# A change to a kernel

A Trainium2 kernel in raw Bass. Each change is traced through the code before it is run; then its result is given, and at the end why.

## The inputs

From the reference program:

~~~python
kernel_name = 'mk_conv_seq_d4_conv_nhwc384_r4_611aa4'
~~~

The reference program's inputs, by name, type and shape:

~~~text
x: float32 [4, 32, 32, 96]
L0_conv_sin: float32 [32, 32, 8]
L0_conv_cos: float32 [32, 32, 8]
L0_conv_mask: float32 [12, 1024, 1024]
L0_conv_pos_w: float32 [3, 3, 1, 96]
L0_conv_pos_b: float32 [96]
L0_conv_ln1_g: float32 [96]
L0_conv_ln1_b: float32 [96]
L0_conv_q_w: float32 [96, 96]
L0_conv_q_b: float32 [96]
L0_conv_k_w: float32 [96, 96]
L0_conv_k_b: float32 [96]
L0_conv_v_w: float32 [96, 96]
L0_conv_v_b: float32 [96]
L0_conv_lepe_w: float32 [5, 5, 1, 96]
L0_conv_lepe_b: float32 [96]
L0_conv_out_w: float32 [96, 96]
L0_conv_out_b: float32 [96]
L0_conv_ln2_g: float32 [96]
L0_conv_ln2_b: float32 [96]
L0_conv_fc1_w: float32 [96, 384]
L0_conv_fc1_b: float32 [384]
L0_conv_fc2_w: float32 [384, 96]
L0_conv_fc2_b: float32 [96]
L0_conv_dw_w: float32 [3, 3, 1, 384]
L0_conv_dw_b: float32 [384]
L1_conv_ln_g: float32 [96]
L1_conv_ln_b: float32 [96]
L1_conv_w_in: float32 [384, 96]
L1_conv_w_out: float32 [96, 192]
L1_conv_f_wih_fw: float32 [288, 192]
L1_conv_f_whh_fw: float32 [288, 96]
L1_conv_f_bih_fw: float32 [288]
L1_conv_f_bhh_fw: float32 [288]
L1_conv_f_wih_rv: float32 [288, 192]
L1_conv_f_whh_rv: float32 [288, 96]
L1_conv_f_bih_rv: float32 [288]
L1_conv_f_bhh_rv: float32 [288]
L1_conv_b_wih_fw: float32 [288, 192]
L1_conv_b_whh_fw: float32 [288, 96]
L1_conv_b_bih_fw: float32 [288]
L1_conv_b_bhh_fw: float32 [288]
L1_conv_b_wih_rv: float32 [288, 192]
L1_conv_b_whh_rv: float32 [288, 96]
L1_conv_b_bih_rv: float32 [288]
L1_conv_b_bhh_rv: float32 [288]
L2_conv_n1_g: float32 [96]
L2_conv_n1_b: float32 [96]
L2_conv_w_in: float32 [96, 192]
L2_conv_b_in: float32 [192]
L2_conv_k_conv: float32 [3, 3, 1, 192]
L2_conv_on_g: float32 [192]
L2_conv_on_b: float32 [192]
L2_conv_w_out: float32 [192, 96]
L2_conv_b_out: float32 [96]
L2_conv_n2_g: float32 [96]
L2_conv_n2_b: float32 [96]
L2_conv_w1: float32 [96, 384]
L2_conv_b1: float32 [384]
L2_conv_w2: float32 [384, 96]
L2_conv_b2: float32 [96]
L3_conv_n1_g: float32 [96]
L3_conv_n1_b: float32 [96]
L3_conv_w_in: float32 [96, 192]
L3_conv_b_in: float32 [192]
L3_conv_k_conv: float32 [3, 3, 1, 192]
L3_conv_on_g: float32 [192]
L3_conv_on_b: float32 [192]
L3_conv_w_out: float32 [192, 96]
L3_conv_b_out: float32 [96]
L3_conv_n2_g: float32 [96]
L3_conv_n2_b: float32 [96]
L3_conv_w1: float32 [96, 384]
L3_conv_b1: float32 [384]
L3_conv_w2: float32 [384, 96]
L3_conv_b2: float32 [96]
~~~

## The kernel

This version passes the check below. Parts that the changes do not touch are left out, as marked.

~~~python
import concourse.bass as bass
from concourse import mybir
from concourse.alu_op_type import AluOpType as ALU
from contextlib import ExitStack, contextmanager
F = mybir.dt.float32
BF = mybir.dt.bfloat16
H16 = mybir.dt.float16
ACT = mybir.ActivationFunctionType
AX = mybir.AxisListType
NB = 4
HH = 32
L = HH * HH
N = NB * L
C = 96
# ... lines 15 to 18 left out
BANK = 512
def cols(b):
    return slice(b * L, (b + 1) * L)
# ... lines 22 to 62 left out
def border(padded, width):
    _, _, rows, columns = padded.shape
    inner = slice(width, rows - width)
    return [padded[:, :, 0:width, :], padded[:, :, rows - width:rows, :],
            padded[:, :, inner, 0:width], padded[:, :, inner, columns - width:columns]]
def layernorm(nc, tag, srcs, dsts, gains, biases, means, eps, beside=None):
# ... lines 69 to 71 left out
    with ExitStack() as ctx:
# ... lines 73 to 76 left out
        mean = [ctx.enter_context(nc.psum_tensor(f"{tag}_mean{i}", [C, L], F)) for i in range(2)]
        var = ctx.enter_context(nc.psum_tensor(f"{tag}_var", [tiles, BANK], F))
        mean_ok, centered, squared, squares_used, dev_ok, inv_ok, spread_ok, scaled, done = map(
# ... lines 80 to 145 left out
def project(nc, tag, sources, weight, tiles, rows, finish, engine):
    ring = 4
    with ExitStack() as ctx:
        product = [ctx.enter_context(nc.psum_tensor(f"{tag}_product{k}", [128, L], F)) for k in range(ring)]
# ... lines 150 to 172 left out
def depthwise(nc, tag, jobs, size, on_tensor, batch=tuple(range(NB))):
    work = [(k, b, half) for k in range(len(jobs)) for b in batch for half in range(2)]
    own, shared = work[:len(work) - on_tensor], work[len(work) - on_tensor:]
# ... lines 176 to 178 left out
    with ExitStack() as ctx:
        sem = lambda name: ctx.enter_context(semaphore(nc, f"{tag}_{name}"))
        tap_done, ident_ok, diag_ok, summed, taken = map(sem, ("tap_done", "ident", "diag", "summed", "taken"))
        ident = ctx.enter_context(nc.sbuf_tensor(f"{tag}_ident", [P, P], F))
        diag = {k: ctx.enter_context(nc.sbuf_tensor(f"{tag}_diag{k}", [P, T_, P], F)) for k in diag_jobs}
        out_ps = [ctx.enter_context(nc.psum_tensor(f"{tag}_sum{i}", [P, BANK], F)) for i in range(8)]
        block = ctx.enter_context(nc.Block())
        HALF = HH // 2
        part = lambda t, b, rows: t[:, cols(b)].rearrange("p (y x) -> p y x", y=HH)[:, 0:rows]
# ... lines 188 to 194 left out
        def _(act):
            act.wait_ge(ident_ok, 2)
            for k in diag_jobs:
                for tap in range(T_):
                    act.activation(diag[k][:, tap, :], ident[:, :], ACT.Identity,
                                   scale=jobs[k][1][:, tap:tap + 1]).then_inc(diag_ok, 1)
# ... lines 201 to 224 left out
        def _(ve):
            done = 0
            for k in range(len(jobs)):
                padded, taps, bias, addend, out = jobs[k]
                images = [(b, HALF * sum((k, b, half) in own for half in range(2))) for b in batch]
                images = [(b, rows) for b, rows in images if rows]
                for tap in range(T_):
                    dy, dx = tap // size, tap % size
                    for b, rows in images:
                        window = padded[:, b, dy:dy + rows, dx:dx + HH]
                        dst = part(out, b, rows)
# ... lines 236 to 239 left out
                        elif tap == 0:
                            ve.scalar_tensor_tensor(dst, window, taps[:, 0:1], part(addend, b, rows), ALU.mult,
                                                    ALU.add).then_inc(tap_done, 1)
                        else:
                            ve.wait_ge(tap_done, done - len(images) + 1)
                            ve.scalar_tensor_tensor(dst, window, taps[:, tap:tap + 1], dst, ALU.mult,
                                                    ALU.add).then_inc(tap_done, 1)
                        done += 1
                if bias is not None and addend is not None:
                    for b, rows in images:
                        ve.wait_ge(tap_done, done - len(images) + 1)
                        dst = part(out, b, rows)
                        ve.tensor_scalar(dst, dst, bias, None, ALU.add).then_inc(tap_done, 1)
                        done += 1
ND = 4
SCANS = ('f_fw', 'b_rv', 'f_rv', 'b_fw')
NG = 3
T = 16
NC = L // T
GC = 2 * NB
PRODUCTS = ((0, 0), (0, 1), (1, 0), (1, 1), (0, 2), (2, 0))
GATE_ROWS = (C, C + 2)
def gate_tiles(nc, ctx):
    sb = lambda n, shape, dt=F: ctx.enter_context(nc.sbuf_tensor("g_" + n, shape, dt, side="right"))
    return dict(w_out=sb("w_out", [C, 2, C]), w_in=sb("w_in", [C, 4 * C]),
                wi=sb("wi", [C + 2, 2, 3, ND * NG, 128], BF), wp=sb("wp", [C + 1, 2, ND * NG, 128], H16),
                unscale=sb("unscale", [C, 2]))
def gate_loads(nc, ctx, d, gates):
    raw = lambda n, rows: ctx.enter_context(nc.sbuf_tensor("g_" + n, [rows, ND * NG, C], F))
    gates.update(wih=[raw(f"wih{k}", GATE_ROWS[k]) for k in range(2)], whh=raw("whh", C + 1),
                 loaded=ctx.enter_context(semaphore(nc, "g_loaded")))
    return [(gates["wih"][0][:, :, :], d["L1_wih"][0:C]), (gates["wih"][1][:, :, :], d["L1_wih"][C:2 * C + 2]),
            (gates["whh"][:, :, :], d["L1_whh"]), (gates["w_in"][:, :], d["L1_w_in"]),
            (gates["w_out"][:, :, :], d["L1_w_out"].rearrange("(s p) c -> p s c", p=C))]
GATE_LOADS = 5
def down_and_gates(nc, tag, x, h, w, gates):
# ... lines 276 to 278 left out
    wi, wp, unscale, wih, whh = (gates[n] for n in ("wi", "wp", "unscale", "wih", "whh"))
    recycle(nc)
    with ExitStack() as c:
        tmp = lambda n, s, dt=F: c.enter_context(nc.sbuf_tensor("g_" + n, s, dt))
        sem = lambda n: c.enter_context(semaphore(nc, f"g_{n}"))
        rests = [tmp(f"rest{k}", [K[k], ND * NG, C]) for k in range(2)]
        ident, ones, row_max, largest = tmp("ident", [C + 1, C + 1]), tmp("ones", [1, C + 2]), \
            tmp("row_max", [C + 1, 1]), tmp("largest", [1, 1])
        power, scale, negated = tmp("power", [C + 2, 1], I32), tmp("scale", [C + 2, 1], I32), tmp("negated", [C + 2, 1])
        ring = 3
        product = [c.enter_context(nc.psum_tensor(f"{tag}_product{k}", [C, L], F)) for k in range(ring)]
        in_row, everywhere = (c.enter_context(nc.psum_tensor(f"g_{n}", s, F))
                              for n, s in (("in_row", [1, BANK]), ("everywhere", [C + 2, BANK])))
        ready, taken = sem("down_ready"), sem("down_taken")
        ident_ok, absolute, step, turned, sent, high = map(sem, ("ident_ok", "absolute", "step", "turned", "sent", "high"))
        part0, rest0, part1 = map(sem, ("wi_part0", "wi_rest0", "wi_part1"))
# ... lines 295 to 297 left out
        def _(po):
# ... lines 299 to 304 left out
            po.memset(wp[:, :, :, C:128], 0.0)
        @block.scalar
        def _(act):
            act.wait_ge(gates["loaded"], 16 * GATE_LOADS)
            act.activation(magnitude, whole, ACT.Abs).then_inc(absolute, 1)
            act.wait_ge(step, 8)
            act.activation(wp[:, 0, :, 0:C], whole, ACT.Copy).then_inc(high, 1)
# ... lines 312 to 339 left out
        def _(ve):
# ... lines 341 to 354 left out
            ve.tensor_scalar(scale[:, :], power[:, :], -1.0, (254 + 14) * E23, ALU.mult,
# ... lines 356 to 360 left out
            by = scale[:, :].bitcast(F)
            ve.tensor_scalar(negated[:, :], by, -1.0, None, ALU.mult).then_inc(step, 1)
            ve.wait_ge(step, 7)
            of_gate = lambda t: t.rearrange("p (d g) c -> p d g c", g=NG)
            keep_way, update = of_gate(whole), of_gate(whole)[:, :, 1, :]
            ve.tensor_scalar(keep_way[:, :, 0, :], keep_way[:, :, 0, :], by[0:C + 1], None, ALU.mult)
            ve.tensor_scalar(keep_way[:, :, 2, :], keep_way[:, :, 2, :], by[0:C + 1], None, ALU.mult)
            ve.tensor_scalar(update, update, negated[0:C + 1, :], None, ALU.mult).then_inc(step, 1)
# ... lines 369 to 374 left out
            add(1)
            ve.wait_ge(high, 1)
            ve.tensor_tensor(wp[:, 1, :, 0:C], whole, wp[:, 0, :, 0:C], ALU.subtract)
            for k in range(2):
                ve.wait_ge(part0, k + 1)
                ve.tensor_tensor(rests[k][:, :, :], wih[k][:, :, :], wi[0:K[k], k, 0, :, 0:C],
                                 ALU.subtract).then_inc(rest0, 1)
            add(2)
            for k in range(2):
                ve.wait_ge(part1, k + 1)
                ve.tensor_tensor(wi[0:K[k], k, 2, :, 0:C], rests[k][:, :, :], wi[0:K[k], k, 1, :, 0:C], ALU.subtract)
            add(3)
def gru_phase(nc, inner, Y, wi, wp, unscale):
    with ExitStack() as c:
        def sb(n, s, d=F): return c.enter_context(nc.sbuf_tensor("g_" + n, s, d))
# ... lines 390 to 406 stand in the diff
                   for uk, t in n_bank.items()}
        column = lambda u, t: t if u == 0 else T - 1 - t
        def projections(pe, chunk, items):
            k = chunk % 2
            for d, g, half, i in items:
                u, K, (px, pw) = d // 2, (96, 98)[half], PRODUCTS[i]
                at = T + chunk * T if u == 0 else L - chunk * T
                o = n_terms[u, k][:, (d % 2) * NB:(d % 2 + 1) * NB, 2, :] if g == 2 else \
                    zr_bank[u, k][:, 1 - g, d % 2, :, 0:T]
                x = inner[0:K, half, px, :, at:at + T]
                first = d % 2 == 0 and half == 0 and g != 1 and i == 0
                pe.matmul(o, wi[0:K, half, pw, d * NG + g, :], x, start=first, stop=False, skip_group_check=True)
        items = [(d, g, half, i) for d in range(ND) for g in range(NG) for half in range(2)
                 for i in range(len(PRODUCTS))]
        @block.tensor
        def _(pe):
            pe.wait_ge(init, 4)
            projections(pe, 0, items)
            for s in range(L):
                chunk, t = divmod(s, T)
# ... lines 427 to 449 stand in the diff
                                    items[q * len(items) // (2 * T):(q + 1) * len(items) // (2 * T)])
        @block.vector
        def _(ve):
            for u in range(2):
                ve.memset(gates[u][:, :, :], 0.0).then_inc(init, 1)
                ve.wait_ge(init, 2 * u + 1)
                ve.memset(gates[u][:, :, 2:3], 1.0)
                ve.memset(hp[u][0:96, :, :], 0.0)
                ve.memset(hp[u][96:97, :, 1], 1.0)
                ve.memset(hp[u][96:97, :, 0], 0.0)
                ve.memset(hs[u][:, :, :, :], 0.0).then_inc(init, 1)
            ve.wait_ge(init, 4)
# ... lines 462 to 475 stand in the diff
                ve.wait_ge(n_and_zh[u], 2 * s + 2)
                keep = flat(gates[u][:, :, 0:6:3])
                ve.tensor_tensor_scan(flat(hp[u][0:C]), keep, flat(e1[u][:, :, :]), 0.0, ALU.mult,
                                      ALU.subtract).then_inc(h1_ok[u], 1)
                ve.tensor_tensor_scan(flat(hs[u][:, t % 2]), keep, flat(e1[u][:, :, :]), 0.0, ALU.mult,
                                      ALU.subtract).then_inc(h_ok[u], 1)
            def low_part(u, t, s):
                ve.wait_ge(h_ok[u], s + 1)
                ve.tensor_tensor(hp[u][0:C, :, 0], hs[u][:, t % 2, :, 1], hp[u][0:C, :, 1],
                                 ALU.subtract).then_inc(h2_ok[u], 1)
            for s in range(L):
                chunk, t = divmod(s, T)
                k = chunk % 2
                before_n(0, k, t, s)
                z_times_h(0, t, s)
                new_h(0, t, s)
                before_n(1, k, t, s)
                low_part(0, t, s)
                z_times_h(1, t, s)
                new_h(1, t, s)
                low_part(1, t, s)
        @block.scalar
        def _(act):
            to_gate, to_tanh = act.alloc_register("g_to_gate"), act.alloc_register("g_to_tanh")
            act.reg_load(to_gate, unscale[0:1, 0:1].bitcast(mybir.dt.int32))
            act.reg_load(to_tanh, unscale[0:1, 1:2].bitcast(mybir.dt.int32))
            act.preload_act_table(ACT.Sigmoid)
            for s in range(L):
# ... lines 504 to 515 stand in the diff
            yv = Y[:, :, :].rearrange("p d (b t) -> p d b t", b=NB)
            for s in range(L):
                for u in range(2):
                    po.wait_ge(h_ok[u], s + 1)
                    if u:
                        po.sem_inc(seen, 1)
# ... lines 522 to 528 stand in the diff
LAG = 2
BESIDE = (0, 1, 2, 3)
OTHER_TAPS = [tap for tap in range(25) if tap != 12]
def attention(nc, mask, q_rows, k_rows, v_tokens, o_parts, vpad, lepe, lepe_w):
    with ExitStack() as ctx:
        sb = lambda name, shape, dt=F: ctx.enter_context(nc.sbuf_tensor("a_" + name, shape, dt))
        sem = lambda name: ctx.enter_context(semaphore(nc, "a_" + name))
        masks = [[sb(f"mask{i}{c}", [128, L]) for c in range(4)] for i in range(2)]
        qs = [sb(f"q{i}", [KR, BANK], BF) for i in range(2)]
        ks = [sb(f"k{i}", [KR, L], BF) for i in range(2)]
        vs = [sb(f"v{i}", [128, 8, 32]) for i in range(2)]
        negated = [sb(f"negated{i}", [128, L]) for i in range(4)]
        negmax = [sb(f"negmax{i}", [128, 1]) for i in range(4)]
        probs = [sb(f"probs{i}", [128, L]) for i in range(2)]
        probs_t = [sb(f"probs_t{i}", [128, 8, BANK]) for i in range(2)]
# ... lines 544 to 547 left out
        scores = [ctx.enter_context(nc.psum_tensor(f"a_scores{i}", [128, L], F)) for i in range(2)]
        turned = [ctx.enter_context(nc.psum_tensor(f"a_turned{i}", [128, 4, 128], F)) for i in range(3)]
        o_ps = ctx.enter_context(nc.psum_tensor("a_o", [128, BANK], F))
# ... lines 551 to 570 left out
        def _(sp):
            sp.wait_ge(cleared, 4)
            def body(h, first, last):
                for half in range(2):
                    for b in range(NB):
                        p = b % 2
                        g = h * GROUPS_PER_HEAD + half * NB + b
                        if not (first and half == 0 and b < 2):
                            sp.wait_ge(scored, 4 * (g - 1))
                        one = slice(h, h + 1) if isinstance(h, int) else bass.ds(h, 1)
# ... lines 581 to 583 left out
                        if not (first and half == 0 and b < 3):
# ... lines 585 to 587 left out
                            gone = one if (b == 3 or half == 1) else (slice(h - 1, h) if isinstance(h, int)
# ... lines 589 to 603 left out
        def _(po):
# ... lines 605 to 628 left out
            def body(h, first, last):
                for half in range(2):
                    for b in range(NB):
                        g = h * GROUPS_PER_HEAD + half * NB + b
                        if not (first and half == 0 and b < 2):
# ... lines 634 to 636 left out
                        po.sem_inc(v_may, 1)
                        po.wait_ge(convolved, done(g))
                        po.tensor_copy(vs[b % 2][:, :, 0:8], head).then_inc(v_ok, 1)
                        if b == 1 and not (half == 0 and first) and not (last and half == 1):
# ... lines 641 to 657 left out
        def _(pe):
# ... lines 659 to 671 left out
            def values(g, p, part, guard):
                if part == 0:
# ... lines 674 to 676 left out
                if guard and part == 0:
                    pe.wait_ge(o_taken, g)
                for j in range(4):
                    kt = 4 * part + j
                    mm = pe.matmul(o_ps[32 * j:32 * j + 32, :], vs[p][:, kt, :], probs_t[p][:, kt, :],
                                   start=(part == 0), stop=(part == 1), tile_position=(0, 32 * j))
                if part == 1:
# ... lines 684 to 694 left out
            def body(h, first, last):
                for m, gi, c in chunk_steps():
                    n = h * CHUNKS_PER_HEAD + m
                    g = h * GROUPS_PER_HEAD + gi
                    if first and m == 0:
                        score(0, 0, 0, 0, 0, False)
                    if not (last and m == CHUNKS_PER_HEAD - 1):
                        ga = gi + (c == 3)
                        score(n + 1, (c + 1) % 4, ga % 2, h * GROUPS_PER_HEAD + ga, m + 1, not (first and m < 1))
                    if not (first and m == 0):
                        turn(n - 1, (m - 1) % CHUNKS_PER_HEAD, first and m < 3, first and m < 2)
                    if c == 2 and not (first and gi == 0):
                        values(g - 1, (gi - 1) % 2, 0, not (first and gi < 2))
                    if c == 0 and not (first and gi < 2):
# ... lines 709 to 715 left out
        def copy_turned(eng, half, n, m, g, gi, first):
            eng.wait_ge(turned_ok[half], n + 1)
            if m % 4 == 0 and not (first and gi < 2):
# ... lines 719 to 726 left out
        def _(ve):
            def body(h, first, last):
                for m, gi, c in chunk_steps():
# ... lines 730 to 735 left out
                    if not (first and m < 4):
                        ve.wait_ge(expd, n - 3)
                    ve.sem_inc(max_may, 1)
                    ve.tensor_tensor_reduce(out=negated[m % 4][:, :], in0=scores[m % 2][:, :],
                                            in1=masks[half][c][:, :], scale=-1.0, scalar=3.0e38, op0=ALU.add,
                                            op1=ALU.min, accum_out=negmax[m % 4][:, :]).then_inc(maxed, 1)
                    if not (first and m < LAG):
                        copy_turned(ve, 0, n - LAG, (m - LAG) % CHUNKS_PER_HEAD,
                                    h * GROUPS_PER_HEAD + (m - LAG) // 4, ((m - LAG) // 4) % GROUPS_PER_HEAD, first)
# ... lines 745 to 749 left out
        def _(act):
# ... lines 751 to 755 left out
            def body(h, first, last):
                for m, gi, c in chunk_steps():
# ... lines 758 to 760 left out
                    if not (first and m < 2):
                        act.wait_ge(turned_ok[1], n - 1)
                    act.activation(probs[m % 2][:, :], negated[m % 4][:, :], ACT.Exp, bias=negmax[m % 4][:, :],
                                   scale=-1.0).then_inc(expd, 1)
                    if not (first and m == 0):
                        copy_turned(act, 1, n - 1, (m - 1) % 32, h * GROUPS_PER_HEAD + (m - 1) // 4,
                                    ((m - 1) // 4) % GROUPS_PER_HEAD, first)
                    if c == 1 and not (first and gi < 2):
                        take_o(g - 2, (gi - 2) % GROUPS_PER_HEAD, not (first and gi < 4))
# ... lines 770 to 774 left out
def bass_program(nc, d):
    RETIRED.clear()
    q_rows = nc.dram_tensor("q_rows", [NB, NH, 9 * HD, L], BF, kind="Internal").ap()
    k_rows = nc.dram_tensor("k_rows", [NB, NH, 9 * HD, L], BF, kind="Internal").ap()
    o_parts = nc.dram_tensor("o_parts", [NH, 2, NB, 4, 9, BANK], F, kind="Internal").ap()
    with ExitStack() as ctx:
        x = ctx.enter_context(nc.sbuf_tensor("x", [C, N], F))
        eps5 = ctx.enter_context(nc.sbuf_tensor("eps5", [C, 1], F))
        eps6 = ctx.enter_context(nc.sbuf_tensor("eps6", [C, 1], F))
# ... lines 784 to 803 left out
        with ExitStack() as gates_ctx:
            gates = retention_block(nc, d, x, v, vector_pairs, mean96, eps6, q_rows, k_rows, o_parts, gates_ctx)
            gru_block(nc, x, v, mean96, eps5, gates)
# ... lines 807 to 820 left out
def packed_vectors(nc, ctx, d):
    out, pairs = {}, []
    for table, names, rows in (("channel_vectors", CHANNEL_VECTORS, C), ("hidden_vectors", HIDDEN_VECTORS, 128)):
        t = ctx.enter_context(nc.sbuf_tensor(table, [rows, sum(tiles for _, tiles in names)], F))
        at = 0
        for name, tiles in names:
            out[name] = t[:, at:at + tiles]
            at += tiles
# ... lines 829 to 831 left out
    sb = lambda name, shape: ctx.enter_context(nc.sbuf_tensor(f"{tag}_{name}", shape, F))
# ... lines 833 to 838 left out
def feed_forward(nc, d, x, xn, w, gates):
    tag = "m0"
    recycle(nc)
    with ExitStack() as ctx:
        sb = lambda name, shape, dt=F: ctx.enter_context(nc.sbuf_tensor(f"{tag}_{name}", shape, dt))
        loads = gate_loads(nc, ctx, d, gates)
        h = [sb(f"h{f}", [128, N]) for f in range(FT)]
        with ExitStack() as c2:
            pad = [c2.enter_context(nc.sbuf_tensor(f"{tag}_pad{f}", [128, NB, HH + 2, HH + 2], F)) for f in range(FT)]
            clear(nc, tag, [strip for p in pad for strip in border(p, 1)], loads, gates["loaded"])
# ... lines 849 to 859 left out
        down_and_gates(nc, tag + "_down", x, h, w, gates)
def rows_and_values(nc, v, xn, weights, vw, tables, rows, vt, vpad, lepe, lepe_w):
    jobs = [(b, side) for b in range(NB) for side in "qk"]
    with ExitStack() as c:
        sb = lambda name, shape, dt=F: c.enter_context(nc.sbuf_tensor("r_" + name, shape, dt))
        sem = lambda name: c.enter_context(semaphore(nc, "r_" + name))
        parts = {side: sb(side + "_parts", [C, 3, N], BF) for side in "qk"}
        turned = [sb(f"turned{i}", [C, 2, L]) for i in range(4)]
        product = [c.enter_context(nc.psum_tensor(f"r_product{i}", [C, L], F)) for i in range(3)]
        tokens = [c.enter_context(nc.psum_tensor(f"r_tokens{i}", [128, 4, 128], F)) for i in range(2)]
        rows_ready, values_ready, tokens_ready = sem("rows_ready"), sem("values_ready"), sem("tokens_ready")
        rotated, values_taken, tokens_taken = sem("rotated"), sem("values_taken"), sem("tokens_taken")
        summed, part0, rest0, part1, part2, sent = map(sem, ("summed", "part0", "rest0", "part1", "part2", "sent"))
        block = c.enter_context(nc.Block())
        piece = lambda n, p: parts[jobs[n][1]][:, p, cols(jobs[n][0])]
# ... lines 875 to 923 left out
        def _(act):
# ... lines 925 to 927 left out
            def centre(b):
                act.wait_ge(values_taken, b + 1)
                act.activation(lepe[:, cols(b)].rearrange("c (y x) -> c y x", y=HH), vpad[:, b, 2:2 + HH, 2:2 + HH],
                               ACT.Identity, bias=v["L0_lepe_b"][:, :], scale=lepe_w[:, 12:13])
# ... lines 932 to 955 left out
        def _(sp):
            for n, (b, side) in enumerate(jobs):
                sp.wait_ge(part2, n + 1)
                pairing = rows[side][b].rearrange("h (c i j) t -> (h c) i j t", i=3, j=3)
                for other in range(3):
                    dst = pairing[:, :, other] if side == "q" else pairing[:, other]
                    sp.dma_start(dst, parts[side][:, :, cols(b)]).then_inc(sent, 16)
            sp.wait_ge(sent, 16 * 3 * len(jobs))
def retention_block(nc, d, x, v, vector_pairs, mean96, eps6, q_rows, k_rows, o_parts, gates_ctx):
    with ExitStack() as outer:
# ... lines 966 to 973 left out
        with ExitStack() as ctx:
# ... lines 975 to 983 left out
            pairs += [(vw[0:C, :], d["L0_v_w"]), (vw[C:C + 1, :], d["L0_v_b"].rearrange("(o c) -> o c", o=1)),
                      (pos_w[:, :], d["L0_pos_w"]), (lepe_w[:, :], d["L0_lepe_w"])] + [
                          (trig[n][:, :], d["L0_" + n].unsqueeze(0).broadcast_to([NH, HD, L])) for n in trig]
# ... lines 987 to 1011 left out
        gates = gate_tiles(nc, gates_ctx)
        recycle(nc)
        with ExitStack() as ctx:
            sb = lambda name, shape, dt=F: ctx.enter_context(nc.sbuf_tensor("o_" + name, shape, dt))
            sem = lambda name: ctx.enter_context(semaphore(nc, "o_" + name))
            part = [sb(f"part{i}", [C, 4, 2, BANK]) for i in range(3)]
# ... lines 1018 to 1020 left out
            inverse = [ctx.enter_context(nc.psum_tensor(f"o_inverse{i}", [C, L], F)) for i in range(2)]
            loaded = [sem(f"loaded{i}") for i in range(3)]
            norm_in, head_ok, halved, summed, pairs_ok, inv_ok, spread_ok, normed, added = map(
# ... lines 1024 to 1026 left out
            def _(sp):
                for b in range(NB):
                    if b == 3:
                        sp.wait_ge(summed, 1)
                    for half in range(2):
                        for j in range(4):
                            sp.dma_start(part[b % 3][:, j, half, :], o_parts[:, half, b, j, 0:8, :]
# ... lines 1034 to 1061 left out
            def _(ve):
# ... lines 1063 to 1068 left out
                for b in range(NB):
                    p, o = part[b % 3], total[b % 2][:, :, :]
# ... lines 1071 to 1081 left out
        with ExitStack() as ctx:
# ... lines 1083 to 1089 left out
            feed_forward(nc, d, x, xn, mlp_w, gates)
    return gates
def project_and_split(nc, xn, w_in, y, z, inner):
    with ExitStack() as ctx:
        sem = lambda name: ctx.enter_context(semaphore(nc, "s_" + name))
        product = [ctx.enter_context(nc.psum_tensor(f"s_in_product{m}", [C, L], F)) for m in range(4)]
        ready, part0, rest0, part1, gated = map(sem, ("in_ready", "part0", "rest0", "part1", "gated"))
        block = ctx.enter_context(nc.Block())
        parts = lambda h, b: [inner[0:C, h, p, b, T:T + L] for p in range(3)]
# ... lines 1099 to 1109 left out
        def _(act):
            for b in range(NB):
                for h in range(2):
                    act.wait_ge(ready, 4 * b + h + 1)
                    act.activation(parts(h, b)[0], product[h][:, :], ACT.Copy).then_inc(part0, 1)
                for h in range(2):
                    act.wait_ge(rest0, 2 * b + h + 1)
                    act.activation(parts(h, b)[1], y[:, h, cols(b)], ACT.Copy).then_inc(part1, 1)
# ... lines 1118 to 1121 left out
        def _(ve):
            for b in range(NB):
                for h in range(2):
                    ve.wait_ge(part0, 2 * b + h + 1)
                    ve.tensor_tensor(y[:, h, cols(b)], product[h][:, :], parts(h, b)[0],
                                     ALU.subtract).then_inc(rest0, 1)
                for h in range(2):
                    ve.wait_ge(part1, 2 * b + h + 1)
                    ve.tensor_tensor(parts(h, b)[2], y[:, h, cols(b)], parts(h, b)[1], ALU.subtract)
def gru_block(nc, x, v, mean96, eps5, gates):
    with ExitStack() as outer:
        z = outer.enter_context(nc.sbuf_tensor("s_z", [C, 2, N], F))
        with ExitStack() as mid:
            y = mid.enter_context(nc.sbuf_tensor("s_y", [C, ND, N], F))
            with nc.sbuf_tensor("s_inner", [C + 2, 2, 3, NB, L + 2 * T], BF) as inner:
                xn = y[:, 2, :]
                def borders(po):
                    po.memset(inner[0:C, :, :, :, 0:T], 0.0)
                    po.memset(inner[0:C, :, :, :, L + T:L + 2 * T], 0.0)
# ... lines 1141 to 1144 left out
                project_and_split(nc, xn, gates["w_in"], y, z, inner)
                gru_phase(nc, inner, y, gates["wi"], gates["wp"], gates["unscale"])
            with ExitStack() as ctx:
# ... lines 1148 to 1150 left out
                pair = ((0, 3), (2, 1))
                @block.vector
                def _(ve):
                    for i in range(2 * NB):
                        a, b = pair[i // NB]
                        ve.tensor_tensor(y[:, a, cols(i % NB)], y[:, a, cols(i % NB)], y[:, b, cols(i % NB)],
                                         ALU.add).then_inc(added, 1)
                    for i in range(2 * NB):
                        ve.wait_ge(gated, i + 1)
                        zi = z[:, i // NB, cols(i % NB)]
                        ve.tensor_tensor(zi, zi, y[:, pair[i // NB][1], cols(i % NB)], ALU.mult)
                @block.scalar
                def _(act):
                    for i in range(2 * NB):
                        a, b = pair[i // NB]
                        act.wait_ge(added, i + 1)
                        act.activation(y[:, b, cols(i % NB)], y[:, a, cols(i % NB)], ACT.Silu).then_inc(gated, 1)
        w_out = gates["w_out"]
# ... lines 1169 to 1176 left out
def ema_weights(nc, ctx, d, layer, v):
    t_ = layer.lower()
    sb = lambda name, shape: ctx.enter_context(nc.sbuf_tensor(f"{t_}_{name}", shape, F))
# ... lines 1180 to 1182 left out
    w.update(raw=raw, w_in=sb("w_in_g", [C, 2 * C]), w_out=sb("w_out_g", [C, 2, C + 1]), w1=sb("w1_g", [C, FFN]),
# ... lines 1184 to 1191 left out
def ema_prepare(nc, ctx, layers):
    recycle(nc)
    sb = lambda name, shape, dt=F: ctx.enter_context(nc.sbuf_tensor("e_" + name, shape, dt))
# ... lines 1195 to 1198 left out
    with ExitStack() as c:
        tmp = lambda name, shape, dt=F: c.enter_context(nc.sbuf_tensor("e_" + name, shape, dt))
# ... lines 1201 to 1203 left out
        folded = c.enter_context(nc.psum_tensor("e_folded", [128, 2, 6], F))
        centred = c.enter_context(nc.psum_tensor("e_centred", [C + 1, 2, 2], F))
        filled, set_up, scanned, paired, bias_ok, plain_ok, centred_ok, scaled, summed, meaned, chosen_ok = map(
# ... lines 1207 to 1235 left out
        def _(act):
            act.wait_ge(set_up, 1)
            act.wait_ge(filled, 7)
            for part in PARTS:
                rows = slice(part, part + 32)
                act.activation(chosen[rows, :], ident[rows, part:part + TURNS], ACT.Copy).then_inc(chosen_ok, 1)
            act.wait_ge(chosen_ok, len(PARTS))
            act.activation(spread[:, :, :], chosen[:, :].unsqueeze(2).broadcast_to([128, TURNS, 128]), ACT.Copy)
        @block.tensor
        def _(pe):
            for i, w in enumerate(layers):
                raw, to = w["raw"], folded[:, i, :]
                for f in range(FT):
                    pe.matmul(to[:, 3 + f:4 + f], raw["w1"][:, f * 128:(f + 1) * 128], w["n2_b"],
                              start=(i == 0 and f == 0), stop=True, skip_group_check=True)
                for m in range(2):
                    pe.matmul(to[0:C, m:m + 1], raw["w_in"][:, m * C:(m + 1) * C], w["n1_b"], start=False, stop=True,
                              skip_group_check=True)
                for s in range(2):
                    mm = pe.matmul(to[0:C, 2:3], raw["w_out"][:, s, :], w["on_b"][:, s:s + 1], start=False,
                                   stop=(s == 1), skip_group_check=True)
# ... lines 1257 to 1259 left out
            for i, w in enumerate(layers):
                mm = pe.matmul(centred[:, i, :], centre[:, :], w["plain"][:, :], start=(i == 0), stop=True,
                               skip_group_check=True)
# ... lines 1263 to 1309 left out
def ema_layers(nc, layers, x, out, matrices):
# ... lines 1311 to 1313 left out
    own = lambda i: slice((i % NB) * L, (i % NB + 1) * L)
    part = lambda i, h: slice((i % NB) * L + h * BANK, (i % NB) * L + (h + 1) * BANK)
    bank = lambda h: slice(h * BANK, (h + 1) * BANK)
    R = C + 1
    with ExitStack() as c:
        sb = lambda name, shape, dt=F: c.enter_context(nc.sbuf_tensor("e_" + name, shape, dt))
# ... lines 1320 to 1330 left out
        mix = [c.enter_context(nc.psum_tensor(f"e_mix{i}", [128, L], F)) for i in range(2)]
        turn = [c.enter_context(nc.psum_tensor(f"e_turn{i}", [128, BANK], F)) for i in range(2)]
        ring = [c.enter_context(nc.psum_tensor(f"e_ring{i}", [128, BANK], F)) for i in range(2)]
        f_centred, f_var, f_spread, in_ready = map(sem, ("f_centred", "f_var", "f_spread", "in_ready"))
        m_var, m_spread, up_ready, down_ready = map(sem, ("m_var", "m_spread", "up_ready", "down_ready"))
        turned, mixed, e_var, e_spread, out_ready, whole = map(
            sem, ("turned", "mixed", "e_var", "e_spread", "out_ready", "whole"))
        f_squared, f_copied, f_rooted, padded, turn_taken = map(
            sem, ("f_squared", "f_copied", "f_rooted", "padded", "turn_taken"))
        e_squared, e_copied, e_rooted, m_squared, m_rooted, gelu_ok, unloaded = map(
            sem, ("e_squared", "e_copied", "e_rooted", "m_squared", "m_rooted", "gelu_ok", "unloaded"))
        f_inverted, f_normed, tapped, token_centred, e_inverted, e_normed, e_added, m_inverted, m_normed, m_added = map(
            sem, ("f_inverted", "f_normed", "tapped", "token_centred", "e_inverted", "e_normed", "e_added",
                  "m_inverted", "m_normed", "m_added"))
        f_split, m_split, e_split = map(sem, ("f_split", "m_split", "e_split"))
# ... lines 1346 to 1357 left out
        def _(sp):
            for i in range(NB, ITEMS):
                sp.wait_ge(unloaded, 2 * (i - NB + 1))
                sp.dma_start(out[:, own(i)], x[:, own(i)]).then_inc(stored, 16)
            sp.wait_ge(stored, 16 * NB)
        @block.tensor
        def _(pe):
# ... lines 1365 to 1371 left out
            def spread_half(to, h, parts, done):
                for j in range(4):
                    mm = pe.matmul(to[:, j * 128:(j + 1) * 128], spread[:, 4 * h + j, :], parts[:, :],
                                   start=(j == 0), stop=True, skip_group_check=True)
                mm.then_inc(done, 1)
            def turn_pairs(e, pairs):
                for p in pairs:
                    if p >= 2:
                        pe.wait_ge(turn_taken, TURNS * e + p - 1)
                    for s in range(2):
                        j = (2 * p + s) % TURNS
                        for m in range(2):
                            t = local[e % 2][:, m, :]
                            tile = t[:, j * 128:(j + 1) * 128] if p < TURNS // 2 else t[:, j:L:TURNS]
                            at = (2 * s + m) * C
                            mm = pe.transpose(turn[p % 2][:, at:at + C], tile, ident[0:C, 0:C])
                    mm.then_inc(turned, 1)
            def mix_tile(m):
                w = slice(m * C, (m + 1) * C)
                for j in range(TURNS):
                    pe.matmul(mix[m][0:C, j * 128:(j + 1) * 128], tokens[:, j, w], along_rows[:, :],
                              start=(j % 4 == 0), stop=False, skip_group_check=True)
                for j in range(TURNS):
                    for h in range(2):
                        mm = pe.matmul(mix[m][0:C, h * BANK + j:(h + 1) * BANK:TURNS], tokens[:, TURNS + j, w],
                                       along_columns[:, h * 64:(h + 1) * 64], start=False, stop=(j == TURNS - 1),
                                       skip_group_check=True)
                mm.then_inc(mixed, 1)
            def project_in(f, h):
                for m in range(2):
# ... lines 1402 to 1405 left out
                    pe.matmul(ring[m][0:C, :], weights(f)["w_in"][:, m * C:(m + 1) * C], f_xn[:, bank(h)],
                              start=True, stop=True).then_inc(in_ready, 1)
            def project_up(m, units):
                for u in units:
# ... lines 1410 to 1414 left out
                    pe.matmul(ring[u % 2][:, :], weights(m)["w1"][:, f * 128:(f + 1) * 128], m_xn[:, bank(h)],
                              start=True, stop=True).then_inc(up_ready, 1)
            def project_down(m, h):
                pe.wait_ge(gelu_ok, 2 * FT * m + 5 + h)
                for t in range(FT):
                    mm = pe.matmul(ring[h][0:R, :], weights(m)["w2"][:, t, :], hidden[:, t, bank(h)],
                                   start=(t == 0), stop=(t == FT - 1))
                mm.then_inc(down_ready, 1)
            for k in slots:
                f, v, e, m, g = stages(k)
                if f is not None and f < NB:
                    if k >= 3:
                        pe.wait_ge(e_copied, 2 * (k - 3) + 1)
                    for h in range(2):
                        pe.matmul(mix[0][0:R, bank(h)], centre[:, :], x[:, part(f, h)], start=True,
# ... lines 1430 to 1514 left out
        def _(act):
# ... lines 1516 to 1543 left out
            for k in slots:
                f, v, e, m, g = stages(k)
                if f is not None:
                    if f < NB:
                        act.wait_ge(f_centred, 2 * (f + 1))
                        act.activation(f_squares[:, :], mix[0][0:C, :], ACT.Square).then_inc(f_squared, 1)
                        act.activation(res[:, own(f)], mix[0][0:R, :], ACT.Copy).then_inc(f_copied, 1)
                    else:
                        act.wait_ge(m_added, 2 * (f - NB + 1))
                        act.activation(f_squares[:, :], res[0:C, own(f)], ACT.Square).then_inc(f_squared, 1)
                if e is not None:
                    take_turns(e, range(0, 2))
                if g is not None:
                    for h in range(2):
                        act.wait_ge(whole, 2 * (g - NB) + h + 1)
                        act.activation(x[:, part(g, h)], ring[h][0:C, :], ACT.Copy).then_inc(unloaded, 1)
                if m is not None:
                    act.wait_ge(e_added, 2 * (m + 1))
                    act.activation(m_squares[:, :], res[0:C, own(m)], ACT.Square).then_inc(m_squared, 1)
# ... lines 1563 to 1588 left out
        def _(ve):
# ... lines 1590 to 1600 left out
            def invert(inv, dev, parts, rooted, i, inverted, done):
# ... lines 1602 to 1604 left out
                ve.tensor_scalar(parts[:, :], inv[:, :], 1.0, None, ALU.mult).then_inc(done, 1)
                ve.wait_ge(done, 4 * i + 1)
                ve.tensor_tensor(inv[64:128, :], inv[64:128, :], parts[64:128, :], ALU.subtract).then_inc(done, 1)
                ve.wait_ge(done, 4 * i + 2)
                ve.tensor_scalar(parts[64:128, :], inv[64:128, :], 1.0, None, ALU.mult).then_inc(done, 1)
                ve.wait_ge(done, 4 * i + 3)
                ve.tensor_tensor(parts[96:128, :], inv[96:128, :], parts[96:128, :], ALU.subtract).then_inc(done, 1)
# ... lines 1612 to 1617 left out
            def add_back(ready, i, column, added):
                for h in range(2):
                    ve.wait_ge(ready, 2 * i + h + 1)
                    ve.scalar_tensor_tensor(res[:, part(i, h)], ring[h][0:R, :], weights(i)["bias"][:, column:column + 1],
                                            res[:, part(i, h)], ALU.add, ALU.add).then_inc(added, 1)
# ... lines 1623 to 1721 left out
~~~

## The check

Each version is built for the chip and then run in the instruction-level simulator with its race detector on. The run must end, and the outputs must be finite and agree with the reference within bounds. A version can fail by a data race, a semaphore race, a deadlock, NaN or inf, wrong values, a read of memory that it has not written, or a refusal by the build. The simulator fills memory that was never written with NaN and refuses most reads of bytes that still belong to an earlier tile.

## Change 1, to the kernel above

~~~diff
--- before.py
+++ after.py
@@ -390,17 +390,18 @@
         def sem(n): return c.enter_context(semaphore(nc, "g_" + n))
         hp = [sb(f"hp{u}", [97, GC, 2], H16) for u in range(2)]
         gates = [sb(f"gates{u}", [C, GC, 6]) for u in range(2)]
-        tn = [sb(f"tn{u}", [C, GC, 3]) for u in range(2)]
         e1 = [sb(f"e1{u}", [C, GC, 2]) for u in range(2)]
         hs = [sb(f"hs{u}", [C, 2, GC, 2]) for u in range(2)]
         zr_bank = {(u, k): c.enter_context(nc.psum_tensor(f"g_zr{u}{k}", [128, 2, 2, NB, 2 * T], F))
                    for u in range(2) for k in range(2)}
         n_bank = {(u, k): c.enter_context(nc.psum_tensor(f"g_n{u}{k}", [128, 4, 2 * NB, T], F))
                   for u in range(2) for k in range(2)}
+        tn = {uk: t[0:C, 3].rearrange("p c t -> p (c t)")[:, 0:GC * 3].rearrange("p (c e) -> p c e", e=3)
+              for uk, t in n_bank.items()}
         init, seen = sem("init"), sem("seen")
         pair = lambda n: [sem(f"{n}{u}") for u in range(2)]
-        h1_ok, h2_ok, zr_mm, n_and_gates, pre, n_and_zh, h_ok, y_ok = map(
-            pair, ("h1", "h2", "zr_mm", "n_and_gates", "pre", "n_and_zh", "h", "y"))
+        h1_ok, h2_ok, r_mm, z_mm, n_and_reset, pre, n_and_zh, h_ok, y_and_update = map(
+            pair, ("h1", "h2", "r_mm", "z_mm", "n_and_reset", "pre", "n_and_zh", "h", "y_and_update"))
         block = c.enter_context(nc.Block())
         flat = lambda t: t.rearrange("p c e -> p (c e)")
         n_terms = {uk: t[:, 0:3].rearrange("p a c t -> p (a c) t").rearrange("p (c e) t -> p c e t", e=3)
@@ -427,23 +428,27 @@
                 k = chunk % 2
                 for u in range(2):
                     at = column(u, t)
-                    for e, ok, parts in ((1, h1_ok, 2), (0, h2_ok, 1)):
-                        pe.wait_ge(ok[u], s + 1)
-                        for g in range(2):
-                            for d in range(2):
-                                for part in range(parts):
-                                    mm = pe.matmul(zr_bank[u, k][:, 1 - g, d, :, at],
-                                                   wp[0:97, part, (2 * u + d) * NG + g, :],
-                                                   hp[u][0:97, d * NB:(d + 1) * NB, e], start=False,
-                                                   stop=(e == 0), skip_group_check=True)
-                    mm.then_inc(zr_mm[u], 1)
+                    def gate(g, e, parts):
+                        for d in range(2):
+                            for part in range(parts):
+                                mm = pe.matmul(zr_bank[u, k][:, 1 - g, d, :, at],
+                                               wp[0:97, part, (2 * u + d) * NG + g, :],
+                                               hp[u][0:97, d * NB:(d + 1) * NB, e], start=False,
+                                               stop=(e == 0), skip_group_check=True)
+                        return mm
+                    pe.wait_ge(h1_ok[u], s + 1)
+                    gate(0, 1, 2)
+                    gate(1, 1, 2)
+                    pe.wait_ge(h2_ok[u], s + 1)
+                    gate(0, 0, 1).then_inc(r_mm[u], 1)
                     for d in range(2):
                         for part in range(2):
                             mm = pe.matmul(n_terms[u, k][:, d * NB:(d + 1) * NB, 0:2, at],
                                            wp[0:97, part, (2 * u + d) * NG + 2, :],
                                            hp[u][0:97, d * NB:(d + 1) * NB, :],
                                            start=False, stop=(part == 1), skip_group_check=True)
-                    mm.then_inc(n_and_gates[u], 1)
+                    mm.then_inc(n_and_reset[u], 1)
+                    gate(1, 0, 1).then_inc(z_mm[u], 1)
                     q = 2 * t + u
                     if chunk + 1 < NC:
                         projections(pe, chunk + 1,
@@ -462,14 +467,14 @@
             for u in range(2):
                 ve.sem_inc(h1_ok[u], 1)
                 ve.sem_inc(h2_ok[u], 1)
-                ve.sem_inc(y_ok[u], 1)
+                ve.sem_inc(y_and_update[u], 1)
             def before_n(u, k, t, s):
-                ve.wait_ge(n_and_gates[u], 2 * s + 2)
-                ve.tensor_tensor_scan(flat(tn[u][:, :, :]), flat(gates[u][:, :, 0:6:2]),
+                ve.wait_ge(n_and_reset[u], 2 * s + 2)
+                ve.tensor_tensor_scan(flat(tn[u, k]), flat(gates[u][:, :, 0:6:2]),
                                       flat(n_terms[u, k][0:C, :, :, column(u, t)]),
                                       0.0, ALU.mult, ALU.add).then_inc(pre[u], 1)
             def z_times_h(u, t, s):
-                ve.wait_ge(y_ok[u], s + 1)
+                ve.wait_ge(y_and_update[u], 2 * s + 2)
                 ve.scalar_tensor_tensor(e1[u][:, :, 1], gates[u][:, :, 3], -1.0, hs[u][:, 1 - t % 2, :, 1],
                                         ALU.add, ALU.mult).then_inc(n_and_zh[u], 1)
             def new_h(u, t, s):
@@ -504,12 +509,15 @@
                 chunk, t = divmod(s, T)
                 k = chunk % 2
                 for u in range(2):
-                    zr = zr_bank[u, k][0:C, :, :, :, column(u, t)].rearrange("p g d b -> p g (d b)")
-                    act.wait_ge(zr_mm[u], s + 1)
-                    act.activation(gates[u][:, :, 3:5].rearrange("p c g -> p g c"), zr, ACT.Sigmoid,
-                                   scale=to_gate).then_inc(n_and_gates[u], 1)
+                    update, reset = (zr_bank[u, k][0:C, g, :, :, column(u, t)].rearrange("p d b -> p (d b)")
+                                     for g in range(2))
+                    act.wait_ge(r_mm[u], s + 1)
+                    act.activation(gates[u][:, :, 4], reset, ACT.Sigmoid, scale=to_gate).then_inc(n_and_reset[u], 1)
+                    act.wait_ge(z_mm[u], s + 1)
+                    act.activation(gates[u][:, :, 3], update, ACT.Sigmoid,
+                                   scale=to_gate).then_inc(y_and_update[u], 1)
                     act.wait_ge(pre[u], s + 1)
-                    act.activation(e1[u][:, :, 0], tn[u][:, :, 2], ACT.Tanh,
+                    act.activation(e1[u][:, :, 0], tn[u, k][:, :, 2], ACT.Tanh,
                                    scale=to_tanh).then_inc(n_and_zh[u], 1)
         @block.gpsimd
         def _(po):
@@ -522,7 +530,7 @@
                     h = hs[u][:, s % 2, :, 1].rearrange("p (d b) -> p d b", d=2)
                     token = s if u == 0 else L - 1 - s
                     po.tensor_copy(yv[:, 2 * u:2 * u + 2, :, token:token + 1],
-                                   h.unsqueeze(3)).then_inc(y_ok[u], 1)
+                                   h.unsqueeze(3)).then_inc(y_and_update[u], 1)
 KR = 96
 GROUPS_PER_HEAD = 2 * NB
 CHUNKS_PER_HEAD = 4 * GROUPS_PER_HEAD
~~~

### Trace

1. The diff, hunk by hunk.
   - Allocation: SBUF `tn` goes. `tn[u, k]` becomes a view of row 3 of `n_bank[u, k]` in PSUM. The semaphores become `r_mm`, `z_mm`, `n_and_reset` and `y_and_update`.
   - Tensor queue: reset matmuls raise `r_mm`, then the n matmuls raise `n_and_reset`, then the low-part update matmuls raise `z_mm`.
   - Vector queue: the scan writes `tn[u, k]`, and `z_times_h` waits `y_and_update >= 2 * s + 2`.
   - Scalar queue: one sigmoid becomes two, on `gates[:, :, 4]` and `gates[:, :, 3]`, and the tanh reads PSUM.
   - Pool queue: the y copy increments `y_and_update`.

2. Shape and place of the new `tn`. `n_bank` is [128, 4, 2 * NB, T], so 4 * 8 * 16 = 512 fp32, one 2 KiB bank. `n_terms` takes rows 0:3, columns 0 to 383. `tn` takes `t[0:C, 3]`, of which `[:, 0:GC * 3]` gives columns 384 to 407, viewed as [96, 8, 3]. Nothing overlaps. No PSUM is added, and the four `zr_bank` and four `n_bank` tensors make eight banks.

3. Are the operands of the moved `tn` legal? The scan has one PSUM input (`n_terms`), one SBUF input (`gates`) and an fp32 PSUM output. The Trainium skill's PSUM page allows Vector one tensor input from PSUM and 4-byte writes there. Scalar may read PSUM. All 24 elements are written by the scan before the tanh takes element 2, since `act.wait_ge(pre[u], s + 1)` stands before it. Legal and written.

4. Does anything else touch `n_bank[u, k]` while the scan writes or the tanh reads?
   - The scan of step s waits `n_and_reset >= 2 * s + 2`. The sum needs s+1 PE increments and s+1 Scalar increments. PE cannot give an (s+2)th, because that needs `h1_ok` at s+2, which `new_h` of step s gives. So the n matmuls of step s are complete.
   - The n matmuls of step s+1 follow `pe.wait_ge(h1_ok[u], s + 2)`. `new_h` waits for the tanh through `n_and_zh >= 2 * s + 2`, so they come after it.
   - Projections for chunk+1 write set 1 - k, last read by the tanh at t = 15 of the previous chunk. At t = 0, u = 0, q = 0 the items have d = 0, hence u = 0, behind `h1_ok[0]`. There are 144 items over 32 slots, and d = 2 starts at item 72, q = 16, t = 8, long after `h1_ok[1]`.
   
   The `n_bank` accesses are ordered at bank granularity. A `start` clears bits over the bank but no bytes, and it precedes the next scan into that set.

5. Can the mixed increments of `y_and_update` meet a wait too early? The initial value is 1.
   - s = 0: the wait is for 2, so 1 plus update sigmoid 0. No y copy can come first, since that needs `h_ok` at 1.
   - s = 1: the wait is for 4, so 1 + one copy + two updates. Copy 1 needs `h_ok` at 2, which is later on this Vector queue. Update 2 needs `z_mm` at 3, behind `h2_ok` at 3, later too.
   - s = 1023: 2048 = 1 + 1023 + 1024, again the largest value reachable at that point.
   
   Each wait is met only by the full set.

6. Are the gate columns ready? The scan in `before_n` reads `gates[:, :, 0:6:2]`, columns 0, 2, 4. Column 4 is the reset sigmoid, counted in `n_and_reset`. `z_times_h` and `keep` read column 3, the update sigmoid, counted in `y_and_update`; `new_h` follows `z_times_h` on Vector. For write after read, update s+1 needs `z_mm` at s+2, behind `h2_ok` at s+2. `low_part` gives that after `wait_ge(h_ok[u], s + 1)`, so both `keep` scans have ended. Columns 3 and 4 hold.

7. Index mapping: `gate(g, ...)` writes `zr_bank[u, k][:, 1 - g, ...]`, so g = 0 writes half 1 and g = 1 writes half 0. `update, reset` come from `range(2)`, update half 0 and reset half 1. `gate(0, 0, 1)` is the last reset contribution, after both high parts, so `r_mm` marks a complete reset. Values agree.

8. What does PE write while the reset sigmoid reads? `zr_bank` is [128, 2, 2, NB, 2 * T]: 2 * 2 * 4 * 32 = 512 fp32, one bank holding both halves. Take s = 0, u = 0, k = 0, column 0.
   - PE: `gate(0, 0, 1).then_inc(r_mm[u], 1)`, then four n matmuls into `n_bank[0, 0]`, then `gate(1, 0, 1).then_inc(z_mm[u], 1)` into half 0 of `zr_bank[0, 0]`. Between `r_mm` and `gate(1, 0, 1)` there is no wait.
   - Scalar: `act.wait_ge(r_mm[u], s + 1)`, then the sigmoid reads half 1 of `zr_bank[0, 0]`, partitions 0 to 95.
   
   Does a line hold back the two update matmuls until that read ends? PE's next wait is `h1_ok` of the other u, or a later step. `n_and_reset` is raised by PE and never waited on by PE. Nothing orders the pair.

9. Does it matter that the halves are disjoint bytes? The Trainium skill's PSUM page says that a TensorE write and a ScalarE access in one bank and quadrant at once raise a collision, even on disjoint columns. The output covers partitions 0 to 127, so quadrants 0 to 2 are shared with the read. In time they meet easily: four matmuls of 8 columns take on the order of a hundred nanoseconds, about as long as it takes for the sigmoid to start, and its own read lasts longer.

10. Was this covered before? The removed `act.wait_ge(zr_mm[u], s + 1)` stood behind every matmul of both gates, and PE then wrote only other banks until the next `h1_ok`. That cover went with the split. The update sigmoid itself, behind `z_mm`, is safe: PE's next write to this bank needs `h1_ok` at s+2.

11. Weighing: counts, gate columns, the PSUM `tn` and the index mapping hold. The fault is the unordered pair in `zr_bank[u, k]`, reset read against update matmul, present from s = 0 in every step for both u. Values would be right if only bytes counted, so the remaining doubt is whether the bank conflict is reported for disjoint columns. The forecast is a data race by PSUM bank conflict.

Verdict before the run: it fails with a data race (chance of passing: 27 in 100).

### Result

The version failed with a data race.

~~~text
PsumBankConflict: PSUM bank conflict (core 0): Activation READ(g_zr00) and the earlier PE WRITE(g_zr00) both use PSUM bank 0, partitions 0-31, and nothing orders them: the earlier instruction is PE instruction #5130 and engine Activation is only synchronized with PE instructions through #5124.
Prior Instruction I-6448 :  PE Matmult out=[dt.float32@g_zr00_set+128:[[512, 128], [32, 4]]] in=[dt.float16@g_hp0_set+8:[[16, 97], [2, 4]], dt.float16@g_wp_set+512:[[3072, 97], [1, 128]]] start_tensor_calc=False stop_tensor_calc=True tile_size=(128, 128) tile_position=(0, 0)  update:S[g_z_mm0]++1
Current Instruction I-70828 : ACT Activation wait:S[g_r_mm0]>=1 out=[dt.float32@g_gates0_set+4:[[48, 96], [6, 8]]] in=[dt.float32@g_zr00_set+256:[[512, 96], [32, 8]], 0, R[Activation_g_to_gate], 0] func=ActivationFunctionType.Sigmoid  update:S[g_n_and_reset0]++1
~~~

## Trying a fix

Step 8 found this fault: PE instruction #5130 is the last `gate(1, 0, 1)` matmul, #5124 the matmul raising `r_mm`, and the Activation READ is the reset sigmoid, in `g_zr00`, bank 0. PE must wait for that sigmoid before writing; `n_and_reset` already counts it.

~~~diff
--- before.py
+++ after.py
@@ -449,4 +449,5 @@
                                            start=False, stop=(part == 1), skip_group_check=True)
                     mm.then_inc(n_and_reset[u], 1)
+                    pe.wait_ge(n_and_reset[u], 2 * s + 2)
                     gate(1, 0, 1).then_inc(z_mm[u], 1)
                     q = 2 * t + u
~~~

`2 * s + 2` needs s+1 PE increments and s+1 reset sigmoids, so the reset read ends before the update matmuls. The next increments come after this wait. Scalar's reset read needs only `r_mm`, raised earlier, and the preceding tanh needs only earlier PE work, so no cycle forms. The split sigmoids, PSUM `tn` and matmul order remain. The main risk is a second bank conflict hidden by the first; the recounted accesses show none. Chance of passing: 90 in 100.

The patched version passed the check.

The run confirms that with the reset sigmoid ahead of `gate(1, 0, 1)` no fault is left that the check reports; the patched version was not run on a chip. The patch cures the fault and gives up the overlap of the low-part update matmuls with that sigmoid. "PE must wait" is too strong: `gate(1, 0, 1)` placed before `gate(0, 0, 1)` would also order the pair, at the cost of the changed matmul order.

## Why change 1 failed

The deciding rule, in the message and the Trainium skill's PSUM page, is that two engines sharing a bank and quadrant must be ordered, disjoint columns included. In the earlier kernel, `act.wait_ge(zr_mm[u], s + 1)` came after every gate matmul. By that page an overlap on a chip raises an error and can return wrong data, so a run on a chip could end with that error or with wrong outputs (not run).

The trace in hindsight. The cause was reached: step 8 found the missing wait and step 9 joined it to the bank rule. Recounted: 512 fp32 per bank, four n matmuls of 8 columns, two update matmuls, item 72 at q = 16, and 2048 = 1 + 1023 + 1024; all agree with the code. Step 9's timing, "its own read lasts longer", is an estimate and was not needed, since the check reports missing order rather than measured overlap. The result settles the doubt in step 11: disjoint columns are reported. The trace named no second fault, and the patched version showed none.

To carry over. When a semaphore for a whole group of PSUM matmuls is split so that a reader starts earlier, check whether PE still writes any column of the reader's bank and quadrants after the earlier increment, even when the bytes are disjoint. If it does, something must order those writes and the read, such as a wait on a count that the reader raises, or those matmuls placed before the one that raises the earlier increment.
